# A change to a kernel

A Trainium2 kernel in Tile. Each change is traced through the code before it is run; then its result is given, and at the end why.

## The inputs

From the reference program:

~~~python
kernel_name = 'mk_xattn_ffn_d2_seqx_r4_5add20'
~~~

The reference program's inputs, by name, type and shape:

~~~text
x: float32 [4, 512, 256]
ctx_1024: float32 [4, 512, 256]
L0_xattn_W_diff: float32 [256, 256]
L0_xattn_b_diff: float32 [256]
L0_xattn_ln_g: float32 [256]
L0_xattn_ln_b: float32 [256]
L0_xattn_W1: float32 [1024, 256]
L0_xattn_b1: float32 [1024]
L0_xattn_W2: float32 [256, 1024]
L0_xattn_b2: float32 [256]
L0_ffn_W_in: float32 [256, 256]
L0_ffn_b_in: float32 [256]
L0_ffn_W_gate: float32 [256, 8]
L0_ffn_b_gate: float32 [8]
L0_ffn_W1: float32 [8, 256, 1024]
L0_ffn_b1: float32 [8, 1024]
L0_ffn_W2: float32 [8, 1024, 256]
L0_ffn_b2: float32 [8, 256]
L0_ffn_W_out: float32 [256, 256]
L0_ffn_b_out: float32 [256]
L1_xattn_Wq: float32 [256, 256]
L1_xattn_bq: float32 [256]
L1_xattn_Wk: float32 [256, 256]
L1_xattn_bk: float32 [256]
L1_xattn_Wv: float32 [256, 256]
L1_xattn_bv: float32 [256]
L1_xattn_Wo: float32 [256, 256]
L1_xattn_bo: float32 [256]
L1_ffn_w_red: float32 [256, 16]
L1_ffn_wg: float32 [8, 16]
L1_ffn_W1: float32 [8, 256, 512]
L1_ffn_b1: float32 [8, 512]
L1_ffn_W2: float32 [8, 512, 256]
L1_ffn_b2: float32 [8, 256]
~~~

## The kernel

This version passes the check below. Parts that the changes do not touch are left out, as marked.

~~~python
from contextlib import ExitStack
from itertools import chain
import numpy as np
import concourse.bacc as bacc
import concourse.bass as bass
import concourse.tile as tile
from concourse import mybir
from concourse._compat import with_exitstack
from concourse.bass import ts
from concourse.bass_utils import run_bass_kernel_spmd
from concourse.masks import make_identity
F32 = mybir.dt.float32
AF = mybir.ActivationFunctionType
ALU = mybir.AluOpType
AX = mybir.AxisListType
I32 = mybir.dt.int32
B, S, D = 4, 512, 256
P = 128
NT = S // P
NC = D // P
HD = 1024
NE = 8
H1 = 512
HEADS, DH = 16, 16
NG = 4
RED = 16
LN_EPS = 1e-5
P_EPS = 1e-8
N = B * S
CAP = N
ROW = D + 1
TT = 256
TILES0 = (2 * N + NE * (TT - 1)) // TT
TILES1 = (N + NE * (TT - 1)) // TT
NOWHERE = 1 << 20
@with_exitstack
def xattn_ffn_kernel(ctx: ExitStack, tc: tile.TileContext, a: dict, out: bass.AP):
    nc = tc.nc
    const = ctx.enter_context(tc.tile_pool(name="const", bufs=1))
    wpool = ctx.enter_context(tc.tile_pool(name="weights", bufs=2))
    small = ctx.enter_context(tc.tile_pool(name="small", bufs=3))
    xtp = ctx.enter_context(tc.tile_pool(name="xnT", bufs=2))
    psT = ctx.enter_context(tc.tile_pool(name="psT", bufs=2, space=bass.MemoryType.PSUM))
    fp0 = ctx.enter_context(tc.tile_pool(name="f0", bufs=1))
    layer0 = ExitStack()
    cpool = layer0.enter_context(tc.tile_pool(name="context", bufs=1))
    xs, cs = [], []
    def load_batch(b):
        xb = const.tile([P, NT, D], F32, tag=f"x{b}", name=f"x{b}")
        cb = cpool.tile([P, NT, D + 2], F32, tag=f"c{b}", name=f"c{b}")
        nc.sync.dma_start(xb, a["x"][b].rearrange("(p t) d -> p t d", t=NT))
        nc.sync.dma_start(cb[:, :, 0:D], a["ctx_1024"][b].rearrange("(p t) d -> p t d", t=NT))
        nc.gpsimd.memset(cb[:, :, D : D + 2], 1.0)
        xs.append(xb)
        cs.append(cb)
    load_batch(0)
    ident = const.tile([P, P], F32, tag="ident", name="ident")
    make_identity(nc, ident)
    halved = const.tile([P, NT], F32, tag="halved", name="halved")
    nc.gpsimd.memset(halved, -0.5)
    falling = const.tile([P, NT, NE], F32, tag="falling", name="falling")
    for e in range(NE):
        nc.gpsimd.memset(falling[:, :, e : e + 1], float(NE - e))
    def rows(name, n=D):
        w = const.tile([P, NC, n], F32, tag=name, name=name)
        nc.sync.dma_start(w, a[name].rearrange("(c p) n -> p c n", p=P))
        return w
    def columns(name):
        w = const.tile(list(a[name].shape), F32, tag=name, name=name)
        nc.sync.dma_start(w, a[name])
        return w
    def spread_row(name, n=D):
        w = const.tile([P, n], F32, tag=name, name=name)
        nc.sync.dma_start(w, a[name].partition_broadcast(P))
        return w
    def packed(name):
        padded = wpool.tile([P, NC, HEADS, 32], F32, tag="w1", name=f"{name}_in")
        w = const.tile([P, NC, HEADS, DH], F32, tag=name, name=name)
        nc.sync.dma_start(padded, a[name].rearrange("(c p) (h r) -> p c h r", p=P, r=32))
        for c in range(NC):
            nc.gpsimd.tensor_copy(w[:, c, :, :], padded[:, c, :, 1 : 1 + DH])
        return w.rearrange("p c h d -> p c (h d)")
    def packed_column(name):
        w = const.tile([P, NC], F32, tag=name, name=name)
        for hd in range(HEADS):
            c, r = divmod(hd * DH, P)
            g, j = divmod(hd, 4)
            nc.sync.dma_start(w[r : r + DH, c : c + 1], a[name][32 * j + 1 : 32 * j + 1 + DH, g : g + 1])
        return w
    def load_w1(ap, n):
        w = wpool.tile([P, NC, n], F32, tag="w1", name="w1")
        nc.sync.dma_start(w, ap.rearrange("(c p) n -> p c n", p=P))
        return w
    def load_w2(ap, n):
        w = wpool.tile([P, n // P, D], F32, tag="w2", name="w2")
        nc.sync.dma_start(w, ap.rearrange("(k p) n -> p k n", p=P))
        return w
    wk, wv = packed("Wk_pad"), rows("L1_xattn_Wv")
    bk, bv = packed_column("bk_pad"), spread_row("L1_xattn_bv")
    load_batch(1)
    wdT = rows("WdT")
    b_diff = spread_row("L0_xattn_b_diff")
    ln_g_col, ln_b_col = columns("ln_g_col"), columns("ln_b_col")
    w1_mlp, b1_mlp = load_w1(a["W1T"], HD), columns("b1_mlp_col")
    b2_mlp, w2_mlp = spread_row("L0_xattn_b2"), load_w2(a["W2T"], HD)
    ln_g, ln_b = spread_row("L0_xattn_ln_g"), spread_row("L0_xattn_ln_b")
    w_in = const.tile([P, NC, D + NE], F32, tag="w_in", name="w_in")
    nc.sync.dma_start(w_in[:, :, 0:D], a["L0_ffn_W_in"].rearrange("(c p) n -> p c n", p=P))
    w_gate, b_in = rows("L0_ffn_W_gate", NE), columns("b_in_col")
    b_gate = spread_row("L0_ffn_b_gate", NE)
    load_batch(2)
    load_batch(3)
    def load_later():
        w_out, b_out = rows("L0_ffn_W_out"), spread_row("L0_ffn_b_out")
        wq, bo = packed("Wq_pad"), spread_row("L1_xattn_bo")
        bq = packed_column("bq_pad")
        wo = const.tile([P, NC, D], F32, tag="wo", name="wo")
        for hd in range(HEADS):
            c, r = divmod(hd * DH, P)
            nc.sync.dma_start(wo[r : r + DH, c, :], a["Wo_pad"][32 * hd + 1 : 32 * hd + 1 + DH, :])
        w_red, wg = rows("L1_ffn_w_red", RED), columns("L1_ffn_wg")
        return w_out, b_out, wq, bo, bq, wo, w_red, wg
    before = const.tile([P, P], F32, tag="before", name="before")
    nc.gpsimd.memset(before, 1.0)
    nc.gpsimd.affine_select(
        before, before, pattern=[[1, P]], compare_op=ALU.is_gt, fill=0.0, base=0, channel_multiplier=-1
    )
    ones = const.tile([P, P], F32, tag="ones", name="ones")
    nc.gpsimd.memset(ones, 1.0)
    region = const.tile([P, NT, NE], F32, tag="region", name="region")
    full = const.tile([P, NE, CAP // TT], F32, tag="full", name="full")
    number = const.tile([P, TILES0, NE], F32, tag="number", name="number")
    for e in range(NE):
        nc.gpsimd.memset(region[:, :, e : e + 1], float(e * CAP))
    for j in range(CAP // TT):
        nc.gpsimd.memset(full[:, :, j : j + 1], float(j * TT))
    for i in range(TILES0):
        nc.gpsimd.memset(number[:, i, :], float(i))
    nowhere = const.tile([P, ROW], F32, tag="nowhere", name="nowhere")
    nc.gpsimd.memset(nowhere[:, 0:D], 0.0)
    nc.gpsimd.iota(
        nowhere[:, D:ROW].bitcast(I32), pattern=[[0, 1]], base=NOWHERE, channel_multiplier=0
    )
    sent = [tc.dram_tile([(NE + 1) * CAP, ROW], F32, name=f"sent{layer}") for layer in range(2)]
    came = [tc.dram_tile([picks * N, D], F32, name=f"came{layer}") for layer, picks in enumerate((2, 1))]
    PIECES = 16
    def clear(layer):
        n = (NE + 1) * CAP // PIECES
        for i in range(PIECES):
            piece = nc.sync.dma_start(
                sent[layer][i * n : (i + 1) * n, :].rearrange("(p r) w -> p r w", p=P),
                nowhere.unsqueeze(1).to_broadcast([P, n // P, ROW]),
            )
            tc.keep_in_program_order(piece)
            yield
    keys = [tc.dram_tile([D, S], F32, name=f"keys{b}") for b in range(B)]
    values = [tc.dram_tile([P, NT * D], F32, name=f"values{b}") for b in range(B)]
    def pad(n):
        for _ in range(n):
            yield
    def over(v, n):
        return v.unsqueeze(2).to_broadcast([P, v.shape[1], n])
    def per_token(v, n=NT):
        return v.unsqueeze(1).to_broadcast([P, n, v.shape[1]])
    def normalize(dst, src, engine=None, tts=range(NT)):
        stats = small.tile([P, NT, nc.vector.BN_STATS_DIM], F32, tag="stats", name="stats")
        mv = small.tile([P, NT, nc.vector.BN_AGGR_DIM], F32, tag="mv", name="mv")
        var = small.tile([P, NT], F32, tag="var", name="var")
        rstd = small.tile([P, NT], F32, tag="rstd", name="rstd")
        these = slice(tts[0], tts[-1] + 1)
        for t in tts:
            nc.vector.bn_stats(stats[:, t, :], src[:, t, 0:D])
            nc.vector.bn_aggr(mv[:, t, :], stats[:, t, :])
        nc.vector.tensor_scalar(var[:, these], mv[:, these, 1], LN_EPS, None, ALU.add)
        nc.gpsimd.tensor_tensor(rstd[:, these], var[:, these], halved[:, these], ALU.pow)
        for t in tts:
            (engine or nc.vector).tensor_scalar(
                dst[:, t, 0:D], src[:, t, 0:D], mv[:, t, 0:1], rstd[:, t : t + 1], ALU.subtract, ALU.mult
            )
    def transposed(dst, src, finish=None):
        for c in range(NC):
            ps = psT.tile([P, S], F32, tag="psT", name="psTr")
            for t in range(NT):
                nc.tensor.transpose(ps[:, ts(t, P)], src[:, t, ts(c, P)], ident)
            if finish is not None:
                finish(dst[:, c, :], ps, c)
            elif c % 2:
                nc.scalar.copy(dst[:, c, :], ps)
            else:
                nc.vector.tensor_copy(dst[:, c, :], ps)
    def first_max(lg, ones, k):
        n = lg.shape[1]
        m = small.tile([P, n], F32, tag=f"fm_m{k}", name=f"fm_m{k}")
        key = small.tile([P, n, NE], F32, tag=f"fm_k{k}", name=f"fm_k{k}")
        top = small.tile([P, n], F32, tag=f"fm_t{k}", name=f"fm_t{k}")
        nc.vector.tensor_reduce(m, lg, AX.X, ALU.max)
        nc.vector.tensor_tensor(key, lg, over(m, NE), ALU.is_equal)
        nc.vector.tensor_tensor(key, key, falling[:, 0:n, :], ALU.mult)
        nc.vector.tensor_reduce(top, key, AX.X, ALU.max)
        nc.vector.tensor_tensor(ones[:, :, k, :], key, over(top, NE), ALU.is_equal)
        return m
    class Dispatch:
        def __init__(self, layer, pool):
            self.layer, self.pool, self.group = layer, pool, f"send{layer}"
            self.seen = pool.tile([P, NT + 1, NE], F32, tag="seen0", name="seen0")
            nc.vector.memset(self.seen[:, 0, :], 0.0)
        def rows_of(self, b, picks, pool):
            self.rows = []
            for k in range(picks):
                r = pool.tile([P, NT, ROW], F32, tag=f"rows{k}", name=f"rows{k}", bufs=1)
                nc.gpsimd.iota(
                    r[:, :, D:ROW].bitcast(I32), pattern=[[1, NT], [0, 1]], base=k * N + b * S, channel_multiplier=NT
                )
                self.rows.append(r)
            return self.rows
        def send(self, b, tts, chosen, psum, tag):
# ... lines 217 to 220 left out
            if picks == 2:
                both = small.tile([P, n, NE], F32, tag="both", name="both")
# ... lines 223 to 225 left out
            rank = psum.tile([P, n, NE], F32, tag=tag, name="rank")
            nc.tensor.matmul(rank, before, both, start=True, stop=False)
            nc.tensor.matmul(rank, ones, seen[:, these, :], start=False, stop=True)
            place = small.tile([P, n, NE], F32, tag="place", name="place")
            mine = small.tile([P, n, picks, NE], F32, tag="mine", name="mine")
            at = small.tile([P, n, picks], F32, tag="at", name="at")
            slot = pool.tile([P, n, picks], I32, tag="slot", name="slot", bufs=2)
# ... lines 233 to 248 left out
            if tts[-1] == NT - 1:
                nxt = pool.tile([P, NT + 1, NE], F32, tag=f"seen{(b + 1) % 2}", name=f"seen{b + 1}")
                nc.vector.tensor_copy(nxt[:, 0, :], seen[:, NT, :])
                self.seen = nxt
        def plan(self, psum, tag):
            pool = self.pool
            pn = psum.tile([P, NE], F32, tag=tag, name="pn")
            nc.tensor.matmul(pn, ones, self.seen[:, 0, :], start=True, stop=True)
            n = small.tile([P, NE], F32, tag="n", name="n")
            nc.vector.tensor_copy(n, pn)
            more = small.tile([P, NE, CAP // TT], F32, tag="more", name="more")
            nc.vector.tensor_tensor(more, over(n, CAP // TT), full, ALU.is_gt)
            count = small.tile([P, NE], F32, tag="count", name="count")
            nc.vector.tensor_reduce(count, more, AX.X, ALU.add)
            end = small.tile([P, NE], F32, tag="end", name="end")
            nc.vector.tensor_tensor_scan(end, ones[:, 0:NE], count, 0.0, ALU.mult, ALU.add)
            past = small.tile([P, TILES0, NE], F32, tag="past", name="past")
            e = small.tile([P, TILES0], F32, tag="e_of", name="e_of")
            first = small.tile([P, TILES0], F32, tag="first", name="first")
# ... lines 268 to 278 left out
            total = pool.tile([P, 1], I32, tag="total_i", name="total_i")
            nc.vector.tensor_copy(total, end[:, NE - 1 : NE])
            self.total = nc.values_load(total[0:1, 0:1], min_val=0, max_val=TILES0)
            self.row = pool.tile([P, TILES0], I32, tag="row_i", name="row_i")
            self.expert = pool.tile([P, TILES0], I32, tag="expert_i", name="expert_i")
            nc.vector.tensor_copy(self.row, first)
            nc.vector.tensor_copy(self.expert, e)
        def tiles(self, n_tiles, usual, n, w1_all, w2_all, b1_all, b2_all, func, tp, midp, pm_pool, po_pool, also):
            def load(i):
                e = nc.sync.value_load(self.expert[0:1, i : i + 1], min_val=0, max_val=NE - 1)
                row = nc.sync.value_load(self.row[0:1, i : i + 1], min_val=0, max_val=NE * CAP)
                rows = tp.tile([P, TT // P, ROW], F32, tag="rows", name="rows")
                nc.sync.dma_start(rows, sent[self.layer][bass.ds(row, TT), :].rearrange("(s p) w -> p s w", p=P))
                w1 = load_w1(w1_all[bass.ds(e, 1)].rearrange("o d n -> (o d) n"), n)
                w2 = load_w2(w2_all[bass.ds(e, 1)].rearrange("o k d -> (o k) d"), n)
                b1 = tp.tile([P, n // P], F32, tag="b1", name="b1")
                nc.sync.dma_start(b1, b1_all[:, bass.ds(e * (n // P), n // P)])
                b2 = tp.tile([P, D], F32, tag="b2", name="b2")
                nc.sync.dma_start(b2, b2_all[bass.ds(e, 1), :].to_broadcast([P, D]))
                return rows, w1, w2, b1, b2
            def turn(rows):
                ps = psT.tile([P, NC, TT // P, P], F32, tag="psT", name="psIn")
                for u in range(TT // P):
                    for c in range(NC):
                        nc.tensor.transpose(ps[:, c, u, :], rows[:, u, ts(c, P)], ident)
                inT = tp.tile([P, NC, TT], F32, tag="inT", name="inT")
                nc.vector.tensor_copy(inT, ps.rearrange("p c u n -> p c (u n)"))
                return inT
            def give(rows, w2, b2, mid):
                y = tp.tile([P, TT // P, D], F32, tag="y", name="y")
                def take(u, po):
                    nc.vector.tensor_tensor(y[:, u, :], po, b2, ALU.add)
                    i = nc.gpsimd.indirect_dma_start(
                        out=came[self.layer][:, :],
                        out_offset=bass.IndirectOffsetOnAxis(ap=rows[:, u, D:ROW].bitcast(I32), axis=0),
                        in_=y[:, u, :],
                        in_offset=None,
                        bounds_check=came[self.layer].shape[0] - 1,
                        oob_is_err=False,
                    )
                    tc.declare_no_dep(i.ins, group=f"take{self.layer}", reason="rows of their own")
                    tc.add_to_no_dep_group(f"take{self.layer}", i.ins)
                project(mid, w2, po_pool, take)
            def run(first, last):
                rows, w1, w2, b1, b2 = load(first)
                inT = turn(rows)
                for i in range(first, last):
                    mid = hidden(w1, n, inT, b1, func, midp, pm_pool)
                    now = rows, w2, b2, mid
                    if i + 1 < last:
                        rows, w1, w2, b1, b2 = load(i + 1)
                        inT = turn(rows)
                    give(*now)
                    next(also, None)
# ... lines 333 to 335 left out
    def hidden(w1, n, inT, bias, func, midp, psum):
        m = inT.shape[2]
        mid = midp.tile([P, n // P, m], F32, tag="mid", name="mid")
        for k in range(n // P):
            pm = psum.tile([P, m], F32, tag="pm", name="pm")
            for c in range(NC):
                nc.tensor.matmul(pm, w1[:, c, ts(k, P)], inT[:, c, :], start=c == 0, stop=c == NC - 1)
            if func == AF.Relu and k % 2:
                nc.vector.tensor_scalar(mid[:, k, :], pm, bias[:, k : k + 1], 0.0, ALU.add, ALU.max)
            else:
                nc.scalar.activation(mid[:, k, :], pm, func, bias=bias[:, k : k + 1])
        return mid
    def project(mid, w2, psum, use):
        n = mid.shape[1]
        for t in range(mid.shape[2] // P):
            po = psum.tile([P, D], F32, tag="po", name="po")
            for k in range(n):
                nc.tensor.matmul(po, mid[:, k, ts(t, P)], w2[:, k, :], start=k == 0, stop=k == n - 1)
            use(t, po)
    def probabilities(p, log, src):
        s = small.tile([P, NT], F32, tag="pr_s", name="pr_s")
        r = small.tile([P, NT], F32, tag="pr_r", name="pr_r")
# ... lines 358 to 367 left out
        yield
    def negated(dst, ps, c):
        if c % 2:
            nc.scalar.mul(dst, ps, -1.0)
        else:
            nc.vector.tensor_scalar(dst, ps, -1.0, None, ALU.mult)
    def affine(dst, ps, c):
        nc.vector.tensor_scalar(dst, ps, ln_g_col[:, c : c + 1], ln_b_col[:, c : c + 1], ALU.mult, ALU.add)
    with tc.tile_pool(name="l0a", bufs=2) as lp, tc.tile_pool(name="l0tmp", bufs=2) as tp, tc.tile_pool(
        name="l0mid", bufs=1
    ) as midp, tc.tile_pool(
        name="l0p_m", bufs=3, space=bass.MemoryType.PSUM
    ) as pm_pool, tc.tile_pool(name="l0p_o", bufs=3, space=bass.MemoryType.PSUM) as po_pool:
        qs, ps_, logs, fs = {}, {}, {}, {}
        def front(b):
            xb, cb = xs[b], cs[b]
            q = qs[b] = lp.tile([P, NT, D], F32, tag="q", name=f"q{b}")
            qp = ps_[b] = tp.tile([P, NT, D], F32, tag="qp", name="qp")
            ql = logs[b] = tp.tile([P, NT, D], F32, tag="ql", name="ql")
            kp = tp.tile([P, NT, D], F32, tag="kp", name="kp", bufs=1)
            kl = tp.tile([P, NT, D], F32, tag="kl", name="kl", bufs=1)
            normalize(q, xb)
            yield
            of_q, of_k = probabilities(qp, ql, q), probabilities(kp, kl, cb[:, :, 0:D])
            for _ in of_k:
                next(of_q)
                yield
            nc.vector.tensor_tensor(qp, qp, kp, ALU.subtract)
            nc.gpsimd.tensor_tensor(q, q, per_token(b_diff), ALU.add)
            yield
            nc.vector.tensor_tensor(ql, ql, kl, ALU.subtract)
            yield
        def attend(b):
            cb, q = cs[b], qs[b]
            dT = xtp.tile([P, NC, S], F32, tag="xnT", name="dT")
            lT = lp.tile([P, NC, S], F32, tag="lT", name="lT")
            transposed(dT, ps_[b])
            yield
            transposed(lT, logs[b])
            yield
            es = lp.tile([P, NT, S], F32, tag="es", name="es", bufs=1)
            for m in range(NT):
                pm = pm_pool.tile([P, S], F32, tag="pm", name="pm_sid")
                for c in range(NC):
                    nc.tensor.matmul(pm, lT[:, c, ts(m, P)], dT[:, c, :], start=c == 0, stop=c == NC - 1)
                nc.scalar.activation(es[:, m, :], pm, AF.Exp, scale=-1.0 / D**0.5)
                yield
            neg = tp.tile([P, NT, D], F32, tag="neg", name="neg", bufs=1)
            for t in range(NT):
                pf = po_pool.tile([P, D + 2], F32, tag="po", name="pf")
                for m in range(NT):
                    nc.tensor.matmul(pf, es[:, m, ts(t, P)], cb[:, m, :], start=m == 0, stop=m == NT - 1)
                rs = small.tile([P, 1], F32, tag="rs", name="rs")
                nc.vector.reciprocal(rs, pf[:, D : D + 1])
                nc.vector.scalar_tensor_tensor(
                    neg[:, t, :], pf[:, 0:D], rs, cb[:, t, 0:D], ALU.mult, ALU.subtract
                )
                yield
            diffT = lp.tile([P, NC, S], F32, tag="lT", name="diffT")
            transposed(diffT, neg, negated)
            yield
            f = fs[b] = lp.tile([P, NT, D], F32, tag="f", name="f")
            for t in range(NT):
                pd = po_pool.tile([P, D], F32, tag="po", name="pd")
                for c in range(NC):
                    nc.tensor.matmul(pd, diffT[:, c, ts(t, P)], wdT[:, c, :], start=c == 0, stop=c == NC - 1)
                nc.vector.tensor_tensor(f[:, t, :], pd, q[:, t, :], ALU.add)
                yield
        def perceive(b):
            xb, f = xs[b], fs[b]
            h = tp.tile([P, NT, D], F32, tag="h", name="h", bufs=1)
            normalize(h, f)
            nc.gpsimd.tensor_tensor(f, f, per_token(b2_mlp), ALU.add)
            nc.gpsimd.tensor_tensor(xb, xb, per_token(ln_b), ALU.add)
            yield
            hT = xtp.tile([P, NC, S], F32, tag="xnT", name="hT")
            transposed(hT, h, affine)
            yield
            mid = midp.tile([P, HD // P, S], F32, tag="mid", name="mid")
            for k in range(HD // P):
                pm = pm_pool.tile([P, S], F32, tag="pm", name="pm")
                for c in range(NC):
                    nc.tensor.matmul(pm, w1_mlp[:, c, ts(k, P)], hT[:, c, :], start=c == 0, stop=c == NC - 1)
                nc.scalar.activation(mid[:, k, :], pm, AF.Gelu, bias=b1_mlp[:, k : k + 1])
                yield
            o = tp.tile([P, NT, D], F32, tag="h", name="o", bufs=1)
            for t in range(NT):
                po = po_pool.tile([P, D], F32, tag="po", name="po")
                for k in range(HD // P):
                    nc.tensor.matmul(
                        po, mid[:, k, ts(t, P)], w2_mlp[:, k, :], start=k == 0, stop=k == HD // P - 1
                    )
                    if k % 4 == 3:
                        yield
                nc.vector.tensor_tensor(f[:, t, :], po, f[:, t, :], ALU.add)
                if t % 2:
                    two = range(t - 1, t + 1)
                    normalize(o, f, tts=two)
                    for dst, x, y, op in (o, o, per_token(ln_g, 2), ALU.mult), (xb, xb, o, ALU.add):
                        y = y[:, t - 1 : t + 1, :] if y is o else y
                        nc.vector.tensor_tensor(dst[:, t - 1 : t + 1, :], x[:, t - 1 : t + 1, :], y, op)
                    made.add((b, t // 2))
        def gate_weights():
            ps = psT.tile([P, NC, D], F32, tag="psT", name="psW")
            for m in range(NC):
                for c in range(NC):
                    nc.tensor.transpose(ps[:, m, ts(c, P)], w_in[:, c, ts(m, P)], ident)
            turned = xtp.tile([P, NC, D], F32, tag="xnT", name="turned")
            nc.scalar.copy(turned, ps)
            b_all = xtp.tile([P, NC, P], F32, tag="xnT", name="b_all")
            nc.vector.tensor_copy(b_all, b_in.unsqueeze(2).to_broadcast([P, NC, P]))
            yield
            pg = psT.tile([P, NC, NE], F32, tag="psT", name="pw")
            for c in range(NC):
                for m in range(NC):
                    nc.tensor.matmul(
                        pg[:, c, :], turned[:, m, ts(c, P)], w_gate[:, m, :], start=m == 0, stop=m == NC - 1
                    )
            nc.vector.tensor_copy(w_in[:, :, D : D + NE], pg)
            pb = psT.tile([P, D + NE], F32, tag="psT", name="pb")
            for c in range(NC):
                nc.tensor.matmul(pb[:, ts(c, P)], b_all[:, c, :], ident, start=True, stop=True)
            for c in range(NC):
                nc.tensor.matmul(pb[:, D : D + NE], b_all[:, c, :], w_gate[:, c, :], start=c == 0, stop=c == NC - 1)
            nc.vector.tensor_copy(b_row, pb)
            nc.vector.tensor_tensor(b_row[:, D : D + NE], b_row[:, D : D + NE], b_gate, ALU.add)
            yield
        def select_weights():
            sq = small.tile([NE, RED], F32, tag="wg_sq", name="wg_sq")
            nrm = small.tile([NE, 1], F32, tag="wg_n", name="wg_n")
            nc.vector.tensor_tensor(sq, wg, wg, ALU.mult)
            nc.vector.tensor_reduce(nrm, sq, AX.X, ALU.add)
            nc.vector.tensor_scalar(nrm, nrm, 1e-8, None, ALU.max)
            nc.gpsimd.tensor_tensor(nrm, nrm, halved[0:NE, 0:1], ALU.pow)
            nc.vector.tensor_scalar(sq, wg, nrm, None, ALU.mult)
            yield
            pw = psT.tile([P, S], F32, tag="psT", name="pw")
            nc.tensor.transpose(pw[0:RED, D : D + NE], sq, ident[0:NE, 0:NE])
            for c in range(NC):
                nc.tensor.transpose(pw[0:RED, ts(c, P)], w_red[:, c, :], ident)
            turned = xtp.tile([P, NC, S], F32, tag="xnT", name="turned")
            nc.vector.tensor_copy(turned[0:RED, 0, 0 : D + NE], pw[0:RED, 0 : D + NE])
            yield
            pg = psT.tile([P, NC, NE], F32, tag="psT", name="pw")
            for c in range(NC):
                nc.tensor.matmul(
                    pg[:, c, :], turned[0:RED, 0, ts(c, P)], turned[0:RED, 0, D : D + NE], start=True, stop=True
                )
            nc.vector.tensor_copy(w_sel, pg)
            yield
        def choose(b, half):
            while (b, half) not in made:
                yield
            xb, two = xs[b], range(2 * half, 2 * half + 2)
            these = slice(2 * half, 2 * half + 2)
            if half == 0:
                xns[b] = tp.tile([P, NT, D], F32, tag="neg", name="xn", bufs=1)
                send.rows_of(b, 2, tp)
            xn, to = xns[b], list(send.rows)
            normalize(xn, xb, tts=two)
            yield
            ps = psT.tile([P, NC, 2, P], F32, tag="psT", name="psGate")
            for c in range(NC):
                for u, t in enumerate(two):
                    nc.tensor.transpose(ps[:, c, u, :], xn[:, t, ts(c, P)], ident)
            xnT = tp.tile([P, NC, 2 * P], F32, tag="gT", name="gT", bufs=1)
            nc.scalar.copy(xnT, ps.rearrange("p c u n -> p c (u n)"))
            yield
            lg = small.tile([P, 2, NE], F32, tag="lg", name="lg")
            pts = []
            for u, t in enumerate(two):
                pt = po_pool.tile([P, D + NE], F32, tag="po", name="pt")
                for c in range(NC):
                    nc.tensor.matmul(pt, xnT[:, c, ts(u, P)], w_in[:, c, :], start=c == 0, stop=c == NC - 1)
                nc.vector.tensor_tensor(lg[:, u, :], pt[:, D : D + NE], b_row[:, D : D + NE], ALU.add)
                nc.vector.tensor_tensor(to[0][:, t, 0:D], pt[:, 0:D], b_row[:, 0:D], ALU.add)
            nc.scalar.copy(to[1][:, these, 0:D], to[0][:, these, 0:D])
            yield
            chosen = small.tile([P, 2, 2, NE], F32, tag="chosen", name="chosen")
            m1 = first_max(lg, chosen, 0)
            rest = small.tile([P, 2, NE], F32, tag="rest", name="rest")
            nc.vector.scalar_tensor_tensor(rest, chosen[:, :, 0, :], -1e30, lg, ALU.mult, ALU.add)
            m2 = first_max(rest, chosen, 1)
            yield
            send.send(b, two, chosen, po_pool, "po")
            nc.gpsimd.tensor_tensor(xb[:, these, :], xb[:, these, :], per_token(b_out, 2), ALU.add)
            yield
            if half == 0:
                shares.append(fp0.tile([P, 2, NT], F32, tag=f"share{b}", name=f"share{b}"))
            share = shares[b][:, :, these]
            nc.vector.tensor_tensor(share[:, 1, :], m2, m1, ALU.subtract)
            nc.scalar.activation(share[:, 1, :], share[:, 1, :], AF.Exp)
            nc.vector.tensor_scalar(share[:, 0, :], share[:, 1, :], 1.0, None, ALU.add)
            nc.vector.reciprocal(share[:, 0, :], share[:, 0, :])
            nc.vector.tensor_tensor(share[:, 1, :], share[:, 1, :], share[:, 0, :], ALU.mult)
            yield
        def remember(b):
            cb = cs[b]
            kc = wpool.tile([P, 2, NC, S], F32, tag="w1", name="kc")
            vc = wpool.tile([P, NT, D], F32, tag="w2", name="vc")
            cT, kc = kc[:, 0, :, :], kc[:, 1, :, :]
            for c in range(NC):
                ps = psT.tile([P, S], F32, tag="psT", name="psTr1")
                for t in range(NT):
                    nc.tensor.transpose(ps[:, ts(t, P)], cb[:, t, ts(c, P)], ident)
                nc.scalar.copy(cT[:, c, :], ps)
                yield
            for m in range(NC):
                ps = psT.tile([P, S], F32, tag="psT", name="pk")
                for c in range(NC):
                    nc.tensor.matmul(ps, wk[:, c, ts(m, P)], cT[:, c, :], start=c == 0, stop=c == NC - 1)
                nc.scalar.activation(kc[:, m, :], ps, AF.Identity, bias=bk[:, m : m + 1])
                yield
            nc.sync.dma_start(keys[b].rearrange("(m p) s -> p m s", p=P), kc)
            for t in range(0, NT, 2):
                pv = psT.tile([P, 2, D], F32, tag="psT", name="pv")
                for u in range(2):
                    for c in range(NC):
                        nc.tensor.matmul(
                            pv[:, u, :], cT[:, c, ts(t + u, P)], wv[:, c, :], start=c == 0, stop=c == NC - 1
                        )
                    yield
                nc.vector.tensor_tensor(
                    vc[:, t : t + 2, :], pv, bv.unsqueeze(1).to_broadcast([P, 2, D]), ALU.add
                )
                yield
            nc.sync.dma_start(values[b], vc.rearrange("p t d -> p (t d)"))
        def together(*steps):
            steps = [x for x in steps if x is not None]
            while steps:
                steps = [x for x in steps if next(x, "end") != "end"]
        made, xns, shares = set(), {}, []
        send = Dispatch(0, fp0)
        w_sel = fp0.tile([P, NC, NE], F32, tag="w_sel", name="w_sel")
        b_row = fp0.tile([P, D + NE], F32, tag="b_row", name="b_row")
        both = lambda b: chain(choose(b, 0), choose(b, 1))
        clear0 = clear(0)
        together(front(0))
        together(remember(0))
        together(attend(0), remember(1), front(1))
        w_out, b_out, wq, bo, bq, wo, w_red, wg = load_later()
        together(gate_weights())
        together(select_weights())
        together(perceive(0), attend(1), front(2), clear0)
        together(perceive(1), both(0), attend(2), front(3))
        together(perceive(2), both(1), attend(3))
        together(perceive(3), both(2), remember(2), both(3), remember(3))
    layer0.close()
    heads = ctx.enter_context(tc.tile_pool(name="heads", bufs=1))
    kTs, vas, qTs = [], [], []
    def places(pool):
        i = len(kTs)
        kT = pool.tile([P, NG, S], F32, tag=f"kT{i}", name=f"kT{i}")
        qT = pool.tile([P, NG, S], F32, tag=f"qT{i}", name=f"qT{i}")
        va = pool.tile([P, NT, HEADS, 32], F32, tag=f"va{i}", name=f"va{i}")
# ... lines 623 to 625 left out
        for w in (kT, qT, va):
            tc.keep_in_program_order(nc.gpsimd.memset(w, 0.0))
            yield
        tc.keep_in_program_order(nc.gpsimd.memset(va[:, :, :, 0:1], 1.0))
        for r in range(4):
            tc.keep_in_program_order(nc.gpsimd.memset(kT[32 * r : 32 * r + 1, :, :], 1.0))
            yield
    def fetch(b):
        kT, va = kTs[b % 2], vas[b % 2]
        for hd in range(HEADS):
            g, r = divmod(hd, 4)
            tc.keep_in_program_order(
                nc.sync.dma_start(kT[32 * r + 1 : 32 * r + 1 + DH, g, :], keys[b][hd * DH : (hd + 1) * DH, :])
            )
            if r == 3:
                yield
        vc = heads.tile([P, NT, HEADS, DH], F32, tag="vc", name="vc1")
        tc.keep_in_program_order(nc.sync.dma_start(vc.rearrange("p t h d -> p (t h d)"), values[b]))
        yield
        for t in range(NT):
            tc.keep_in_program_order(nc.gpsimd.tensor_copy(va[:, t, :, 1 : 1 + DH], vc[:, t, :, :]))
            yield
    with tc.tile_pool(name="f0tmp", bufs=2) as tp, tc.tile_pool(
        name="f0mid", bufs=2
    ) as midp, tc.tile_pool(
        name="f0p_m", bufs=3, space=bass.MemoryType.PSUM
    ) as pm_pool, tc.tile_pool(name="f0p_o", bufs=3, space=bass.MemoryType.PSUM) as po_pool:
# ... lines 653 to 659 left out
        for b in range(B):
            y1 = tp.tile([P, NT, D], F32, tag="xn", name="y1")
            y2 = tp.tile([P, NT, D], F32, tag="tT", name="y2")
# ... lines 663 to 669 left out
            aT = xtp.tile([P, NC, S], F32, tag="xnT", name="aT")
            transposed(aT, y1)
            def add_x(t, po, xb=xs[b]):
                nc.vector.tensor_tensor(xb[:, t, :], po, xb[:, t, :], ALU.add)
            project(aT, w_out, po_pool, add_x)
    after = ExitStack()
    fp = after.enter_context(tc.tile_pool(name="f1", bufs=1))
    shares1 = []
    with tc.tile_pool(name="l1a", bufs=2) as lp, tc.tile_pool(name="l1s", bufs=1) as sp, tc.tile_pool(
        name="l1p_s", bufs=6, space=bass.MemoryType.PSUM
    ) as ps_pool:
        AHEAD = 2
# ... lines 682 to 684 left out
        send = Dispatch(1, fp)
        def flipped(dst, src, name):
            for c in range(NC):
                ps = psT.tile([P, S], F32, tag="psT", name=name)
                for t in range(NT):
                    nc.tensor.transpose(ps[:, ts(t, P)], src[:, t, ts(c, P)], ident)
                nc.scalar.copy(dst[:, c, :], ps)
                yield
        def prepare(b):
            xb = xs[b]
            xn = sp.tile([P, NT, D], F32, tag="xn", name="xn1")
            xnT = xtp.tile([P, NC, S], F32, tag="xnT", name="xnT1")
            qc = qcs[b] = sp.tile([P, NC, S], F32, tag="qc", name="qc")
# ... lines 698 to 701 left out
            for m in range(NC):
                ps = psT.tile([P, S], F32, tag="psT", name="pq")
# ... lines 704 to 720 left out
        def scores(kind, i, t, head):
            b, g = divmod(i, NG)
            r = slice(32 * head, 32 * head + 32)
            sc = ps_pool.tile([P, S], F32, tag="sc", name="scT" if kind else "sc")
            of, by = (kTs, qTs) if kind else (qTs, kTs)
            return sc, (of[b % 2][r, g, ts(t, P)], by[b % 2][r, g, :])
        def quartet(i, n):
# ... lines 728 to 738 left out
            for kind, head, sc, _ in made:
                if kind:
                    ex = exs[t, head] = lp.tile([P, S], F32, tag="ex", name="ex", bufs=10)
# ... lines 742 to 745 left out
        def put_greatest(i):
            b, g = divmod(i, NG)
            pt = psT.tile([P, S], F32, tag="psT", name="pt")
            for t in range(NT):
                nc.tensor.transpose(pt[:, ts(t, P)], nms[i % 2][:, t, :, :].rearrange("p j r -> p (j r)"), ident)
            nc.vector.tensor_tensor(qTs[b % 2][:, g, :], pt, qTs[b % 2][:, g, :], ALU.add)
        def weigh(i, t, av):
            b, g = divmod(i, NG)
            for head in range(4):
                nc.tensor.matmul(
                    av[32 * head : 32 * head + 32, :],
                    vas[b % 2][:, t, 4 * g + head, :],
                    exs.pop((t, head)),
                    start=t == 0,
                    stop=t == NT - 1,
                )
        def divide(i, avs):
            b, g = divmod(i, NG)
            if g == 0:
                ctxs[b] = lp.tile([P, NT, HEADS, DH], F32, tag="ctx", name="ctx")
            ps = psT.tile([P, NT, 4, 32], F32, tag="psT", name="psCtx")
            for t in range(NT):
                nc.tensor.transpose(ps[:, t, :, :].rearrange("p j r -> p (j r)"), avs[:, ts(t, P)], ident)
            rs = small.tile([P, NT, 4], F32, tag="rs1", name="rs1")
# ... lines 770 to 776 left out
        def finish(b):
            xb = xs[b]
            cxT = xtp.tile([P, NC, S], F32, tag="xnT", name="cxT")
            yield from flipped(cxT, ctxs[b].rearrange("p t h d -> p t (h d)"), "psTr2")
            for t in range(0, NT, 2):
                po = psT.tile([P, 2, D], F32, tag="psT", name="po1")
# ... lines 783 to 789 left out
        def choose(b):
            (to,) = send.rows_of(b, 1, fp)
            xnT = xtp.tile([P, NC, S], F32, tag="xnT", name="xnT2")
            normalize(to, xs[b], nc.gpsimd if b < B - 1 else nc.vector)
            yield from pad(2)
            yield from flipped(xnT, to, "psTr3")
            pg = psT.tile([P, NT, NE], F32, tag="psT", name="pg1")
            for t in range(NT):
                for c in range(NC):
                    nc.tensor.matmul(
                        pg[:, t, :], xnT[:, c, ts(t, P)], w_sel[:, c, :], start=c == 0, stop=c == NC - 1
                    )
            lg = small.tile([P, NT, NE], F32, tag="lg", name="lg1")
            nc.vector.tensor_copy(lg, pg)
            chosen = small.tile([P, NT, 1, NE], F32, tag="chosen", name="chosen1")
            m1 = first_max(lg, chosen, 0)
            yield from pad(2)
            send.send(b, range(NT), chosen, psT, "psT")
            score = fp.tile([P, NT], F32, tag=f"score{b}", name=f"score{b}")
            z = small.tile([P, NT, NE], F32, tag="z", name="z")
            nc.vector.tensor_tensor(z, lg, over(m1, NE), ALU.subtract)
            nc.scalar.activation(z, z, AF.Exp)
            nc.vector.tensor_reduce(score, z, AX.X, ALU.add)
            nc.vector.reciprocal(score, score)
            shares1.append(score)
            yield
        nms = []
        for i in range(2):
            nms.append(sp.tile([P, NT, 4, 32], F32, tag=f"nm{i}", name="nm"))
# ... lines 819 to 821 left out
        def step():
            while side and next(side[0], "end") == "end":
                side.pop(0)
        with tc.manual_schedule(engines={mybir.EngineType.PE}):
# ... lines 826 to 831 left out
            for i in range(-AHEAD, groups + 1):
                if (i + AHEAD) % NG == 0 and (i + AHEAD) // NG + 1 < B:
                    side.append(prepare((i + AHEAD) // NG + 1))
                for n in range(2 * NT):
# ... lines 836 to 838 left out
                    if n == 0 and i > 0:
                        weigh(i - 1, NT - 1, av)
                        avs = lp.tile([P, S], F32, tag="avs", name="avs")
                        nc.scalar.copy(avs, av)
                    elif n % 2 == 0 and n and 0 <= i < groups:
                        if t == 0:
                            av = psT.tile([P, S], F32, tag="psT", name="av")
# ... lines 846 to 860 left out
    with tc.tile_pool(name="f1tmp", bufs=2) as tp, tc.tile_pool(
        name="f1mid", bufs=2
    ) as midp, tc.tile_pool(
        name="f1p_m", bufs=3, space=bass.MemoryType.PSUM
    ) as pm_pool, tc.tile_pool(name="f1p_o", bufs=3, space=bass.MemoryType.PSUM) as po_pool:
# ... lines 866 to 871 left out
        for b in range(B):
            y1 = tp.tile([P, NT, D], F32, tag="y1", name="y1")
# ... lines 874 to 880 left out
_AS_THEY_ARE = [
# ... lines 882 to 887 left out
def _columns(v):
    return v.reshape(-1, P).T
def _head_columns(w, first=0.0):
    padded = np.zeros((w.shape[0], HEADS, 32), np.float32)
    padded[:, :, 0] = first
    padded[:, :, 1 : 1 + DH] = w.reshape(-1, HEADS, DH)
    return padded.reshape(w.shape[0], HEADS * 32)
def kernel(**inputs):
# ... lines 896 to 913 left out
    for name, v in laid.items():
        v = np.ascontiguousarray(v)
        arrays[f"in_{name}"] = v
        aps[name] = nc.dram_tensor(f"in_{name}", v.shape, mybir.dt.from_np(v.dtype), kind="ExternalInput").ap()
    out = nc.dram_tensor("out_x", (B, S, D), F32, kind="ExternalOutput").ap()
# ... lines 919 to 923 left out
~~~

## The check

Each version is built for the chip and then run in the instruction-level simulator with its race detector on. The run must end, and the outputs must be finite and agree with the reference within bounds. A version can fail by a data race, a semaphore race, a deadlock, NaN or inf, wrong values, a read of memory that it has not written, or a refusal by the build. The simulator fills memory that was never written with NaN and refuses most reads of bytes that still belong to an earlier tile. Tile gives a tile its slot at its first write; tiles of one tag take their slots in the order in which the code first writes them, while other ready work may be reordered; a deadlock over slots is found when the kernel is built.

## Change 1, to the kernel above

~~~diff
--- before.py
+++ after.py
@@ -58,9 +58,6 @@
     make_identity(nc, ident)
     halved = const.tile([P, NT], F32, tag="halved", name="halved")
     nc.gpsimd.memset(halved, -0.5)
-    falling = const.tile([P, NT, NE], F32, tag="falling", name="falling")
-    for e in range(NE):
-        nc.gpsimd.memset(falling[:, :, e : e + 1], float(NE - e))
     def rows(name, n=D):
         w = const.tile([P, NC, n], F32, tag=name, name=name)
         nc.sync.dma_start(w, a[name].rearrange("(c p) n -> p c n", p=P))
@@ -77,9 +74,10 @@
         padded = wpool.tile([P, NC, HEADS, 32], F32, tag="w1", name=f"{name}_in")
         w = const.tile([P, NC, HEADS, DH], F32, tag=name, name=name)
         nc.sync.dma_start(padded, a[name].rearrange("(c p) (h r) -> p c h r", p=P, r=32))
-        for c in range(NC):
-            nc.gpsimd.tensor_copy(w[:, c, :, :], padded[:, c, :, 1 : 1 + DH])
-        return w.rearrange("p c h d -> p c (h d)")
+        def pack():
+            for c in range(NC):
+                nc.gpsimd.tensor_copy(w[:, c, :, :], padded[:, c, :, 1 : 1 + DH])
+        return w.rearrange("p c h d -> p c (h d)"), pack
     def packed_column(name):
         w = const.tile([P, NC], F32, tag=name, name=name)
         for hd in range(HEADS):
@@ -95,7 +93,7 @@
         w = wpool.tile([P, n // P, D], F32, tag="w2", name="w2")
         nc.sync.dma_start(w, ap.rearrange("(k p) n -> p k n", p=P))
         return w
-    wk, wv = packed("Wk_pad"), rows("L1_xattn_Wv")
+    (wk, pack_wk), wv = packed("Wk_pad"), rows("L1_xattn_Wv")
     bk, bv = packed_column("bk_pad"), spread_row("L1_xattn_bv")
     load_batch(1)
     wdT = rows("WdT")
@@ -112,7 +110,8 @@
     load_batch(3)
     def load_later():
         w_out, b_out = rows("L0_ffn_W_out"), spread_row("L0_ffn_b_out")
-        wq, bo = packed("Wq_pad"), spread_row("L1_xattn_bo")
+        (wq, pack), bo = packed("Wq_pad"), spread_row("L1_xattn_bo")
+        pack()
         bq = packed_column("bq_pad")
         wo = const.tile([P, NC, D], F32, tag="wo", name="wo")
         for hd in range(HEADS):
@@ -121,26 +120,29 @@
         w_red, wg = rows("L1_ffn_w_red", RED), columns("L1_ffn_wg")
         return w_out, b_out, wq, bo, bq, wo, w_red, wg
     before = const.tile([P, P], F32, tag="before", name="before")
-    nc.gpsimd.memset(before, 1.0)
-    nc.gpsimd.affine_select(
-        before, before, pattern=[[1, P]], compare_op=ALU.is_gt, fill=0.0, base=0, channel_multiplier=-1
-    )
     ones = const.tile([P, P], F32, tag="ones", name="ones")
-    nc.gpsimd.memset(ones, 1.0)
     region = const.tile([P, NT, NE], F32, tag="region", name="region")
     full = const.tile([P, NE, CAP // TT], F32, tag="full", name="full")
     number = const.tile([P, TILES0, NE], F32, tag="number", name="number")
-    for e in range(NE):
-        nc.gpsimd.memset(region[:, :, e : e + 1], float(e * CAP))
-    for j in range(CAP // TT):
-        nc.gpsimd.memset(full[:, :, j : j + 1], float(j * TT))
-    for i in range(TILES0):
-        nc.gpsimd.memset(number[:, i, :], float(i))
+    falling = const.tile([P, NT, NE], F32, tag="falling", name="falling")
     nowhere = const.tile([P, ROW], F32, tag="nowhere", name="nowhere")
-    nc.gpsimd.memset(nowhere[:, 0:D], 0.0)
-    nc.gpsimd.iota(
-        nowhere[:, D:ROW].bitcast(I32), pattern=[[0, 1]], base=NOWHERE, channel_multiplier=0
-    )
+    def constants():
+        nc.gpsimd.memset(nowhere[:, 0:D], 0.0)
+        nc.gpsimd.iota(
+            nowhere[:, D:ROW].bitcast(I32), pattern=[[0, 1]], base=NOWHERE, channel_multiplier=0
+        )
+        nc.gpsimd.memset(before, 1.0)
+        nc.gpsimd.affine_select(
+            before, before, pattern=[[1, P]], compare_op=ALU.is_gt, fill=0.0, base=0, channel_multiplier=-1
+        )
+        nc.gpsimd.memset(ones, 1.0)
+        for e in range(NE):
+            nc.gpsimd.memset(falling[:, :, e : e + 1], float(NE - e))
+            nc.gpsimd.memset(region[:, :, e : e + 1], float(e * CAP))
+        for j in range(CAP // TT):
+            nc.gpsimd.memset(full[:, :, j : j + 1], float(j * TT))
+        for i in range(TILES0):
+            nc.gpsimd.memset(number[:, i, :], float(i))
     sent = [tc.dram_tile([(NE + 1) * CAP, ROW], F32, name=f"sent{layer}") for layer in range(2)]
     came = [tc.dram_tile([picks * N, D], F32, name=f"came{layer}") for layer, picks in enumerate((2, 1))]
     PIECES = 16
@@ -450,7 +452,6 @@
                     nc.tensor.matmul(pm, w1_mlp[:, c, ts(k, P)], hT[:, c, :], start=c == 0, stop=c == NC - 1)
                 nc.scalar.activation(mid[:, k, :], pm, AF.Gelu, bias=b1_mlp[:, k : k + 1])
                 yield
-            o = tp.tile([P, NT, D], F32, tag="h", name="o", bufs=1)
             for t in range(NT):
                 po = po_pool.tile([P, D], F32, tag="po", name="po")
                 for k in range(HD // P):
@@ -462,10 +463,10 @@
                 nc.vector.tensor_tensor(f[:, t, :], po, f[:, t, :], ALU.add)
                 if t % 2:
                     two = range(t - 1, t + 1)
-                    normalize(o, f, tts=two)
-                    for dst, x, y, op in (o, o, per_token(ln_g, 2), ALU.mult), (xb, xb, o, ALU.add):
-                        y = y[:, t - 1 : t + 1, :] if y is o else y
-                        nc.vector.tensor_tensor(dst[:, t - 1 : t + 1, :], x[:, t - 1 : t + 1, :], y, op)
+                    fo, xo = f[:, t - 1 : t + 1, :], xb[:, t - 1 : t + 1, :]
+                    normalize(f, f, tts=two)
+                    nc.vector.tensor_tensor(fo, fo, per_token(ln_g, 2), ALU.mult)
+                    nc.vector.tensor_tensor(xo, xo, fo, ALU.add)
                     made.add((b, t // 2))
         def gate_weights():
             ps = psT.tile([P, NC, D], F32, tag="psT", name="psW")
@@ -567,20 +568,20 @@
             vc = wpool.tile([P, NT, D], F32, tag="w2", name="vc")
             cT, kc = kc[:, 0, :, :], kc[:, 1, :, :]
             for c in range(NC):
-                ps = psT.tile([P, S], F32, tag="psT", name="psTr1")
+                ps = pm_pool.tile([P, S], F32, tag="pm", name="psTr1")
                 for t in range(NT):
                     nc.tensor.transpose(ps[:, ts(t, P)], cb[:, t, ts(c, P)], ident)
                 nc.scalar.copy(cT[:, c, :], ps)
                 yield
             for m in range(NC):
-                ps = psT.tile([P, S], F32, tag="psT", name="pk")
+                ps = pm_pool.tile([P, S], F32, tag="pm", name="pk")
                 for c in range(NC):
                     nc.tensor.matmul(ps, wk[:, c, ts(m, P)], cT[:, c, :], start=c == 0, stop=c == NC - 1)
                 nc.scalar.activation(kc[:, m, :], ps, AF.Identity, bias=bk[:, m : m + 1])
                 yield
             nc.sync.dma_start(keys[b].rearrange("(m p) s -> p m s", p=P), kc)
             for t in range(0, NT, 2):
-                pv = psT.tile([P, 2, D], F32, tag="psT", name="pv")
+                pv = po_pool.tile([P, 2, D], F32, tag="po", name="pv")
                 for u in range(2):
                     for c in range(NC):
                         nc.tensor.matmul(
@@ -592,26 +593,44 @@
                 )
                 yield
             nc.sync.dma_start(values[b], vc.rearrange("p t d -> p (t d)"))
+        def part(steps, n):
+            for _ in range(n):
+                if next(steps, "end") == "end":
+                    return
+                yield
         def together(*steps):
-            steps = [x for x in steps if x is not None]
             while steps:
                 steps = [x for x in steps if next(x, "end") != "end"]
         made, xns, shares = set(), {}, []
         send = Dispatch(0, fp0)
         w_sel = fp0.tile([P, NC, NE], F32, tag="w_sel", name="w_sel")
         b_row = fp0.tile([P, D + NE], F32, tag="b_row", name="b_row")
-        both = lambda b: chain(choose(b, 0), choose(b, 1))
         clear0 = clear(0)
-        together(front(0))
-        together(remember(0))
-        together(attend(0), remember(1), front(1))
+        fronts, attends, mlps, memory = ([g(b) for b in range(B)] for g in (front, attend, perceive, remember))
+        gates = [chain(choose(b, 0), choose(b, 1)) for b in range(B)]
+        SCORES, HIDDEN = 2 + NT, 1 + HD // P
+        next(fronts[0])
+        pack_wk()
+        together(fronts[0], part(memory[0], 2))
+        constants()
+        together(part(attends[0], SCORES), memory[0], fronts[1])
+        together(attends[0], memory[1])
+        next(mlps[0])
         w_out, b_out, wq, bo, bq, wo, w_red, wg = load_later()
-        together(gate_weights())
+        together(part(attends[1], SCORES), gate_weights(), part(clear0, 4))
         together(select_weights())
-        together(perceive(0), attend(1), front(2), clear0)
-        together(perceive(1), both(0), attend(2), front(3))
-        together(perceive(2), both(1), attend(3))
-        together(perceive(3), both(2), remember(2), both(3), remember(3))
+        for b in range(B):
+            near = lambda steps, n=1: steps[b + n : b + n + 1]
+            together(
+                part(mlps[b], HIDDEN), *near(attends), *near(fronts, 2),
+                *(part(g, 6) for g in near(gates, -1)), part(clear0, 6),
+            )
+            for g in near(mlps):
+                next(g)
+            together(
+                mlps[b], *(part(g, SCORES) for g in near(attends, 2)), *near(gates, -1), part(clear0, 6),
+                *(memory[2:3] if b == 2 else ()), *((gates[3], chain(pad(8), memory[3])) if b == 3 else ()),
+            )
     layer0.close()
     heads = ctx.enter_context(tc.tile_pool(name="heads", bufs=1))
     kTs, vas, qTs = [], [], []
~~~

### Trace

1. Hunks in order.
- a. The `falling` memsets leave the top.
- b. `packed` returns `pack`; the copy out of `padded` (wpool tag "w1", bufs=2) is deferred.
- c. `wk` is packed later by `pack_wk`.
- d. `load_later` calls `pack()` at once.
- e. The fills of `nowhere`, `before`, `ones`, `falling`, `region`, `full`, `number` move into `constants()`.
- f, g. Tile `o` (tag "h") goes; the last normalize works in place on `f`.
- h. `remember` takes PSUM from "pm" and "po" (bufs=3 each) instead of "psT"; `pv` is 512 fp32, one bank.
- i. New schedule with `part`, `near`, `clear0`.

2. Constants: is any read traced before its fill? `constants()` follows `together(fronts[0], part(memory[0], 2))`. `clear0` first reads `nowhere` after `load_later`; `send` and `first_max` come later still. The body of `probabilities` is partly left out; its printed lines name none of these. `halved` stays at the top. Closed.

3. Tag "w1", two slots. First writes: `Wk_pad_in`, `w1_mlp`, `kc`(0). `pack_wk()` is traced before `memory[0]` starts, so `kc`(0) takes the slot of `Wk_pad_in` once the GpSimd copies finish; these follow only the `pow` of `normalize(q, xb)`. `memory[0]` ends in the next `together`, `memory[1]` in the one after (11 nexts each; `together` runs them out), then `Wq_pad_in` with its `pack()`, `kc`(2) at b=2, `kc`(3) at b=3. `memory[2]` is exhausted before b=3. Each predecessor's readers are traced earlier. Tag "w2" runs `w2_mlp`, `vc`(0..3) alike. `wk` is first read at the third next of `memory[0]`, after the pack.

4. Yield counts. `attend`: 2 + 4 scores, 4 `neg`, 1, 4 `f` = 15; SCORES = 6 ends at the last score. `perceive`: 1, 1, 8 hidden, 8 output yields; after the lone `next`, HIDDEN = 9 covers `hT` and the 8 hidden steps. `choose`: 6 yields a half, 12 a gate. Are dictionary reads met? `attends[1]` starts after `fronts[1]` ran out; `attends[b+2]` starts in phase B of b after `fronts[b+2]` ran out in phase A. `next(mlps[b+1])` follows the end of `attends[b+1]`, so `fs` is set. `made` for b-1 is complete before `gates[b-1]` starts. At b=3, `gates[2]` ends in 7 rounds; `gates[3]` spins until `made` holds (3,0), round 5, and `part` does not cap it. `clear0` gets 4+6+6 = 16 pieces by the end of b=0, before the first `send` in phase A of b=1.

5. In-place normalize. `bn_stats` reads `f[:, t, :]` after the add of `po`; `tensor_scalar` rewrites the same elements in full overlap. `f` is not read again after `xo + fo`. Same values as with `o`. Tag "f" (bufs=2): `f`(b+1) is written in phase A of b while `f`(b) lives; `f`(b-1) ended in phase B of b-1. Tag "h": `h`(b+1) follows the transposes of `h`(b). Fine.

6. Tag "neg", bufs=1, shared by `neg` in `attend` and `xn` in `choose`. Phase A of b=1 runs `mlps[1]`, `attends[2]`, `fronts[3]`, `part(gates[0], 6)`. `attends[2]` already gave its 6 score yields in phase B of b=0, so round 1 writes `neg[:, 0, :]` by `scalar_tensor_tensor`. Later in round 1 `choose(0, 0)` makes `xns[0] = tp.tile(..., tag="neg", name="xn", bufs=1)` and writes it in `normalize(xn, xb, tts=two)`. Write order: `neg`(2), then `xn`(0). `xn`(0) needs the release of `neg`(2), whose last readers are the transposes in `transposed(diffT, neg, negated)`, traced in round 5. `xn`(0) then lives to `choose(0, 1)` in phase B, before `neg`(3) in phase A of b=2; that side is clean. The open question: does anything before round 5 of `attends[2]` wait on `xn`(0)?

7. Tag "po" (3 slots) in that phase, by first write. Round 1 `pf`0, round 2 `pf`1, round 3 `pf`2 then `pt`0, `pt`1 of `choose`, round 4 `pf`3. `mlps[1]` uses no "po" here. `pt`0 is written by `matmul(pt, xnT[:, c, ts(u, P)], w_in...)`; `xnT` is copied from `psGate`, the transposes of `xn`. So `pt`0 cannot be written before `xn`(0) has a slot. `pf`3 stands behind `pt`0 and `pt`1 in the tag, and tiles of one tag are first written in code order. `neg[:, 3, :]` is written from `pf`3, and `neg`(2) is released only after all four token tiles are written and transposed. The cycle: `xn`(0) write, needs release of `neg`(2), needs `neg[:, 3, :]`, needs `pf`3, needs first write of `pt`0, needs `xn`(0). Free slots do not break it, since the order within the tag is fixed.

8. A second loop through "psT". `psGate` is traced in round 2; the `psTr` tiles of `transposed(diffT, neg, ...)` in round 5. Those must be first written after `psGate`, which reads `xn`(0), which waits for those very transposes. This cycle holds without "po".

9. Is the reading of "neg" right against the passing code? There `together(perceive(1), both(0), attend(2), front(3))` starts `attend(2)` from its beginning: `xn`(0) is first written in round 1, its half-1 transposes come in round 8, `neg`(2) is first written in round 7 behind `xn`(0). Half 1's `normalize` in round 7 and `psGate` in round 8: `neg`(2) waits on `psGate`, a "psT" tile ahead of round 11's `psTr`; `pf`0 of round 7 can be written, its reader waits, and `psGate` needs no "po". No cycle there. The new schedule reverses the order of the two tiles and puts the holder's finish behind the waiter's consumers.

10. Does the list order save it? `*near(attends)` stands before `part(g, 6) for g in near(gates, -1)`, so `neg` leads. At b=0 `near(gates, -1)` is `steps[-1:0]`, empty, so the first conflict is b=1; b=2 repeats it with `neg`(3) and `xn`(1). At b=3 `xn`(3) follows the round-2 transposes of `xn`(2), clean.

11. Remaining places. PSUM: 2+3+3 = 8 banks, unchanged; "po" was already padded to a bank. `pv` halves have `start=c == 0` in sequence, each group complete before the next clears bits, and data stays. SBUF does not grow. Tag "xnT" in `gate_weights` beside `attends[1]`: `dT`(1), `turned`, `b_all` on two slots; `b_all` waits for `dT`(1), read by scores needing `lT`(1), whose `psTr` precede `pw` in round 2 and follow `psW`, freed by the copy to `turned`. `turned` takes the second slot, which nothing holds, as `hT`(0) is not yet made. That resolves.

12. Weighing. Constants, packing and the in-place normalize close. The "neg" slot cycle of steps 6 to 8 follows from printed lines and the tag write order, on every schedule, and should be reported at build as a deadlock before any simulation.

Verdict before the run: it deadlocks (chance of passing: 7 in 100).

### Result

The version deadlocked.

~~~text
DeadlockException: Deadlock detected!
Tile rows0_1474 (needed by I-1475, InstIota from kernel.py::213) is waiting for a slot of tag 'rows0' (without tag= or offset=, a tile's tag is its name) of pool 'l0tmp' (bufs=1); all of that tag's slots are held by rows0_1032.
Tile rows1_1476 (needed by I-1477, InstIota from kernel.py::213) is waiting for a slot of tag 'rows1' (without tag= or offset=, a tile's tag is its name) of pool 'l0tmp' (bufs=1); all of that tag's slots are held by rows1_1034.
Tile xn_1031 (needed by I-1046, InstTensorScalarPtr from kernel.py::179) is waiting for a slot of tag 'neg' of pool 'l0tmp' (bufs=1); all of that tag's slots are held by neg_999.
If the tiles on a line above must be live at the same time, raise bufs= for their tag or give some of them another tag.
  line 938, in kernel: with tile.TileContext(nc) as tc:
~~~

## Trying a fix

Steps 6 to 8 found this: xn_1031 waits for neg_999, the only slot of "neg". rows0_1474 and rows1_1476 queue behind rows0_1032 and rows1_1034 of the stalled gate. A repair can part the two tiles; "h", freed of `o`, suits `neg` without added space.

~~~diff
--- before.py
+++ after.py
@@ -415,5 +415,5 @@
                 nc.scalar.activation(es[:, m, :], pm, AF.Exp, scale=-1.0 / D**0.5)
                 yield
-            neg = tp.tile([P, NT, D], F32, tag="neg", name="neg", bufs=1)
+            neg = tp.tile([P, NT, D], F32, tag="h", name="neg", bufs=1)
             for t in range(NT):
                 pf = po_pool.tile([P, D + 2], F32, tag="po", name="pf")
~~~

In phase A of b, `mlps[b]` leads with the transposes of `h`(b), then `neg`(b+1) is written and transposed, and only afterwards does `next(mlps[b+1])` write `h`(b+1). Every handover in "h" then follows the last read in code order, and "neg" holds `xn` alone. Shape and bufs are equal, so SBUF does not grow. The remaining risk is another fault in the new schedule that this deadlock hid, perhaps through left-out lines; the printed tags show none. Chance of passing: 89 in 100.

The patched version passed the check.

The pass confirms that parting `neg` from `xn` cures the fault for the check, and that no second fault was hidden; the patched version was not run on a chip. The whole change is kept. `neg`(b+1) now waits for the transposes of `h`(b), so their overlap is given up; the reverse handover adds little, as `h`(b+1) already depends on `neg`(b+1) through `f`. A tag of its own for `xn` was another place.

## Why change 1 failed

By the check's terms, tiles of one tag are first written in code order, and a `bufs=1` tag needs the earlier tile's last reader done before the next write. In the passing kernel `xn` came first (round 1) and `neg` in round 7, and round 8's `psGate` needed nothing from `neg`, so no consumer of the waiting tile stood ahead of the holder's release.

On a chip. The build stops while the instructions are being ordered, so no program exists and nothing reaches a chip.

The trace in hindsight. Step 6 decided it by finding `neg`(2) written ahead of `xn`(0) in the single slot; steps 7 and 8 closed the cycle, and their rounds recount correctly. The message confirms the pair, not which closing edge binds. The repeat at b=2 in step 10 was not run by itself.

Step 3's "these follow only the `pow`" is false: the memsets of `cb` and `halved` are also traced earlier on GpSimd; harmless here. Step 11's "`b_all` waits for `dT`(1)" is not established: the last readers of `turned`, the `pg` matmuls of round 2, are traced before the scores, so that slot may free first; neither way makes a cycle.

Steps 2 and 4 rested on left-out lines of `probabilities` and `send`. The trace named no second fault. The patched version alters one line and keeps the deferred packing, `constants()`, the in-place normalize and the "xnT" order of step 11, so its pass settles those doubts together, for the simulator only.

To carry over. When a change re-interleaves generators and more tiles take a tag than it has slots, list by round which is written first and where its last reader is traced. Then check whether anything needed for that release waits for the later tile, directly or by standing behind a tile made from it in the first-write order of some tag.
